# A change to a kernel

A Trainium2 kernel in Tile. Each change is traced through the code before it is run; then its result is given, and at the end why.

## The reference

~~~python
import numpy as np
import jax
import jax.numpy as jnp
def _softmax(x, axis=-1):
    return jax.nn.softmax(x, axis=axis)
def _gelu(x):
    return jax.nn.gelu(x, approximate=True)
def _silu(x):
    return jax.nn.silu(x)
def _sigmoid(x):
    return jax.nn.sigmoid(x)
def _layernorm(x, axis=-1, eps=1e-05):
    m = jnp.mean(x, axis=axis, keepdims=True)
    v = jnp.var(x, axis=axis, keepdims=True)
    return (x - m) / jnp.sqrt(v + eps)
def _scatter_add(tgt, idx, src, axis=0):
    return tgt.at[idx].add(src)
def _segment_sum(src, seg, n):
    return jax.ops.segment_sum(src, seg, n)
kernel_name = 'mk_adaln_ffn_d1_seqx_r4_637a3e'
def setup_inputs(seed: int=0):
    np.random.seed(seed)
    _w = jnp.asarray
    def _rec_inputs():
        import jax
        import jax.numpy as jnp
        _rk = jax.random.key(seed)
        x = -0.000125 + 0.9999 * jax.random.normal(jax.random.fold_in(_rk, 1), (32, 64, 256), jnp.float32)
        _lenS = 64 - jax.random.randint(jax.random.fold_in(_rk, 7), (32,), 0, max(1, 64 // 4) + 1, jnp.int32)
        _lenS2 = 64 - jax.random.randint(jax.random.fold_in(_rk, 8), (32,), 0, max(1, 64 // 4) + 1, jnp.int32)
        cond_1024 = jax.random.uniform(jax.random.fold_in(_rk, 11), (32, 256), jnp.float32, 0.0, 0.999927)
        return (x, cond_1024)
    x, cond_1024 = _rec_inputs()
    def _L0_cond_setup():
        import jax, jax.numpy as jnp
        import numpy as np
        DT = 0.001
        key = jax.random.key(seed)
        k1, k2 = jax.random.split(key)
        inputs = jax.random.normal(k1, (16, 512, 256), dtype=jnp.float32)
        initial_state = jax.random.uniform(k2, (16, 256), dtype=jnp.float32)
        return {'inputs': inputs, 'initial_state': initial_state}
    _L0_cond_all = _L0_cond_setup()
    _L0_cond_in = {k: v for k, v in _L0_cond_all.items() if k in ()}
    del _L0_cond_all
    def _L0_ffn_setup():
        import jax, jax.numpy as jnp
        import numpy as np
        HID, FFN, E, K = (256, 1024, 8, 2)
        CAP_FACTOR = 1.25
        key = jax.random.key(seed)
        k1, k2, k3, k4 = jax.random.split(key, 4)
        B, T = (4, 512)
        x = jax.random.normal(k1, (B, T, HID), dtype=jnp.float32)
        router_w = jax.random.normal(k2, (E, HID), dtype=jnp.float32) * 0.02
        w1 = jax.random.normal(k3, (E, HID, FFN), dtype=jnp.float32) * 0.02
        w2 = jax.random.normal(k4, (E, FFN, HID), dtype=jnp.float32) * 0.02
        return {'x': x, 'router_w': router_w, 'w1': w1, 'w2': w2}
    _L0_ffn_all = _L0_ffn_setup()
    _L0_ffn_in = {k: v for k, v in _L0_ffn_all.items() if k in ('router_w', 'w1', 'w2')}
    del _L0_ffn_all
    return {'x': x, 'cond_1024': cond_1024, 'L0_ffn_router_w': _L0_ffn_in['router_w'], 'L0_ffn_w1': _L0_ffn_in['w1'], 'L0_ffn_w2': _L0_ffn_in['w2']}
def reference(x, cond_1024, L0_ffn_router_w, L0_ffn_w1, L0_ffn_w2):
    import jax
    import jax.numpy as jnp
    def _L0_cond_ref(inputs, initial_state):
        import jax, jax.numpy as jnp
        import numpy as np
        DT = 0.001
        rates = jax.nn.relu(inputs) * DT
        c = initial_state[:, None, :] + jnp.cumsum(rates, axis=1)
        fl = jnp.floor(c)
        prev = jnp.concatenate([jnp.floor(initial_state)[:, None, :], fl[:, :-1, :]], axis=1)
        spikes = fl - prev
        return spikes / DT
    def _L0_ffn_ref(x, router_w, w1, w2):
        import jax, jax.numpy as jnp
        import numpy as np
        HID, FFN, E, K = (256, 1024, 8, 2)
        CAP_FACTOR = 1.25
        B, T, H = x.shape
        N = B * T
        x_flat = x.reshape(N, H)
        C = max(1, int(CAP_FACTOR * N / E * K))
        logits = x_flat @ router_w.T
        probs = jax.nn.softmax(logits, axis=-1)
        top_v, top_i = jax.lax.top_k(probs, K)
        top_v = top_v / jnp.sum(top_v, axis=-1, keepdims=True)
        out = jnp.zeros_like(x_flat)
        for k in range(K):
            eid = top_i[:, k]
            gate = top_v[:, k]
            onehot = jax.nn.one_hot(eid, E, dtype=jnp.int32)
            pos = jnp.take_along_axis(jnp.cumsum(onehot, axis=0), eid[:, None], axis=1)[:, 0] - 1
            keep = pos < C
            slot = jnp.where(keep, eid * C + pos, E * C)
            buf = jnp.zeros((E * C + 1, H), dtype=x.dtype).at[slot].add(x_flat * keep[:, None].astype(x.dtype))
            expert_in = buf[:E * C].reshape(E, C, H)
            h = jax.nn.gelu(jnp.einsum('ech,ehf->ecf', expert_in, w1), approximate=False)
            y = jnp.einsum('ecf,efh->ech', h, w2)
            tok = y.reshape(E * C, H)[jnp.minimum(slot, E * C - 1)]
            out = out + tok * (gate * keep.astype(x.dtype))[:, None]
        return out.reshape(B, T, H)
    x = x + _L0_ffn_ref(_L0_cond_ref(x, cond_1024), L0_ffn_router_w, L0_ffn_w1, L0_ffn_w2)
    return x
_drawn_inputs = setup_inputs
def setup_inputs(seed=0):
    import zlib
    import numpy as np
    out = dict(_drawn_inputs(seed))
    spreads = {}
    factors = {}
    for name, (base, spread) in spreads.items():
        noise = np.random.default_rng([zlib.crc32(name.encode()), seed]).standard_normal(out[name].shape)
        drawn = base * np.exp(spread * noise) if base else spread * noise
        out[name] = jnp.asarray(drawn.astype(out[name].dtype))
    for name, factor in factors.items():
        out[name] = (out[name] * factor).astype(out[name].dtype)
    return out
~~~

## The kernel

This version passes the check below.

~~~python
from contextlib import ExitStack
import concourse.bass as bass
import concourse.tile as tile
from concourse import mybir
from concourse._compat import with_exitstack
from concourse.masks import make_identity, make_upper_triangular
F32 = mybir.dt.float32
I32 = mybir.dt.int32
U32 = mybir.dt.uint32
AF = mybir.ActivationFunctionType
ALU = mybir.AluOpType
AX = mybir.AxisListType
PSUM = bass.MemoryType.PSUM
DT = 0.001
INV_DT = 999.99995
TINY = 2.0**-126
CAP_FACTOR = 1.25
@with_exitstack
def adaln_ffn_kernel(
    ctx: ExitStack,
    tc: tile.TileContext,
    x: bass.AP,
    cond: bass.AP,
    router_w: bass.AP,
    w1: bass.AP,
    w2: bass.AP,
    out: bass.AP,
):
    nc = tc.nc
    P = 128
    B, T, H = x.shape
    E, _, FF = w1.shape
    K = 2
    N = B * T
    NB = N // P
    HC = H // P
    FC = FF // P
    WE = HC * FF
    assert WE == FC * H
    CAP = max(1, int(CAP_FACTOR * N / E * K))
    NT = (K * N + E * (P - 1)) // P
    MAXT = -(-min(K * CAP, N) // P)
    GB = 4
    NG = NB // GB
    BG = GB * P // T
    xf = x.rearrange("b t h -> (b t) h").rearrange("(i p) h -> p i h", p=P)
    of = out.rearrange("b t h -> (b t) h").rearrange("(i p) h -> p i h", p=P)
    const = ctx.enter_context(tc.tile_pool(name="const", bufs=1))
    wpool = ctx.enter_context(tc.tile_pool(name="weights", bufs=1))
    dram = ctx.enter_context(tc.tile_pool(name="dram", bufs=1, space=bass.MemoryType.DRAM))
    x_sb = const.tile([P, NB, H], F32, name="x_sb")
    for g in range(NG):
        nc.sync.dma_start(x_sb[:, g * GB : (g + 1) * GB, :], xf[:, g * GB : (g + 1) * GB, :])
    cond_sb = const.tile([B, H], F32, name="cond_sb")
    nc.scalar.dma_start(cond_sb, cond)
    rw_sb = const.tile([E, H], F32, name="rw_sb")
    nc.scalar.dma_start(rw_sb, router_w)
    w1_sb = wpool.tile([P, E * WE], F32, name="w1_sb")
    w2_sb = wpool.tile([P, E * WE], F32, name="w2_sb")
    for e in range(E):
        nc.sync.dma_start(
            w1_sb[:, e * WE : (e + 1) * WE].rearrange("p (c f) -> p c f", c=HC),
            w1[e].rearrange("(c p) f -> p c f", p=P),
        )
        nc.sync.dma_start(
            w2_sb[:, e * WE : (e + 1) * WE].rearrange("p (c h) -> p c h", c=FC),
            w2[e].rearrange("(c p) h -> p c h", p=P),
        )
    spk_dram = dram.tile([N, H], F32, name="spk_dram")
    y_dram = dram.tile([NT * P, H], F32, name="y_dram")
    ident = const.tile([P, P], F32, name="ident")
    make_identity(nc, ident)
    tri = const.tile([P, P], F32, name="tri")
    make_upper_triangular(nc, tri)
    trib = const.tile([P, P], F32, name="trib")
    make_upper_triangular(nc, trib)
    for j in range(P // T - 1):
        nc.gpsimd.memset(trib[j * T : (j + 1) * T, (j + 1) * T :], 0.0)
    ones = const.tile([P, P], F32, name="ones")
    nc.gpsimd.memset(ones, 1.0)
    def iota_f(name, shape, pattern, base=0, channel_multiplier=0):
        t_i = const.tile(shape, I32, name=name + "_i")
        nc.gpsimd.iota(t_i, pattern=pattern, base=base, channel_multiplier=channel_multiplier)
        t_f = const.tile(shape, F32, name=name)
        nc.vector.tensor_copy(t_f, t_i)
        return t_f
    iota_p = iota_f("iota_p", [P, P], [[1, P]])
    iota_t = iota_f("iota_t", [P, NT], [[1, NT]])
    iota_x = iota_f("iota_x", [P, MAXT], [[P, MAXT]])
    tok_id = iota_f("tok_id", [P, NB], [[P, NB]], channel_multiplier=1)
    rev_e = iota_f("rev_e", [P, E], [[-1, E]], base=E)
    slot_u = const.tile([P, K, NB], U32, name="slot_u")
    gate = const.tile([P, K, NB], F32, name="gate")
    idx_u = const.tile([P, NT], U32, name="idx_u")
    off_i = const.tile([P, NT], I32, name="off_i")
    with ExitStack() as s1:
        big = s1.enter_context(tc.tile_pool(name="big", bufs=1))
        work = s1.enter_context(tc.tile_pool(name="work", bufs=2))
        ps_c = s1.enter_context(tc.tile_pool(name="ps_c", bufs=2, space=PSUM))
        ps_t = s1.enter_context(tc.tile_pool(name="ps_t", bufs=2, space=PSUM))
        ps_1 = s1.enter_context(tc.tile_pool(name="ps_1", bufs=1, space=PSUM))
        initT = big.tile([P, HC, B], F32, name="initT")
        rwT = big.tile([P, HC, E], F32, name="rwT")
        for c in range(HC):
            tp = ps_t.tile([P, 512], F32, tag="tp", name=f"tpi{c}")
            nc.tensor.transpose(tp[:, :B], cond_sb[:, c * P : (c + 1) * P], ident[:B, :B])
            nc.vector.tensor_copy(initT[:, c, :], tp[:, :B])
            tp = ps_t.tile([P, 512], F32, tag="tp", name=f"tpr{c}")
            nc.tensor.transpose(tp[:, :E], rw_sb[:, c * P : (c + 1) * P], ident[:E, :E])
            nc.vector.tensor_copy(rwT[:, c, :], tp[:, :E])
        lg_ps = ps_1.tile([P, NB, E], F32, name="lg_ps")
        for g in range(NG):
            rates = work.tile([P, GB, H], F32, name="rates")
            nc.vector.tensor_scalar(
                rates, x_sb[:, g * GB : (g + 1) * GB, :], 0.0, DT, ALU.max, ALU.mult
            )
            spk = work.tile([P, HC, GB * P], F32, name="spk")
            for c in range(HC):
                cs = ps_c.tile([P, BG, T], F32, name="cs")
                csf = cs.rearrange("p b t -> p (b t)")
                for i in range(GB):
                    nc.tensor.matmul(
                        csf[:, i * P : (i + 1) * P],
                        rates[:, i, c * P : (c + 1) * P],
                        trib,
                        start=True,
                        stop=True,
                    )
                ini = initT[:, c, g * BG : (g + 1) * BG].unsqueeze(2)
                acc = work.tile([P, BG, T + 1], F32, name="acc")
                nc.vector.tensor_copy(acc[:, :, 0:1], ini)
                nc.vector.tensor_tensor(acc[:, :, 1:], cs, ini.to_broadcast([P, BG, T]), ALU.add)
                rnd = work.tile([P, BG, T + 1], I32, name="rnd")
                nc.vector.tensor_copy(rnd, acc)
                above = work.tile([P, BG, T + 1], F32, name="above")
                nc.vector.tensor_tensor(above, rnd, acc, ALU.is_gt)
                fl = acc
                nc.vector.tensor_tensor(fl, rnd, above, ALU.subtract)
                nc.vector.tensor_tensor(
                    spk[:, c, :].rearrange("p (b t) -> p b t", t=T),
                    fl[:, :, 1:],
                    fl[:, :, :T],
                    ALU.subtract,
                )
                nc.scalar.mul(spk[:, c, :], spk[:, c, :], INV_DT)
            spt = work.tile([P, GB, H], F32, name="spt")
            for i in range(GB):
                for c in range(HC):
                    nc.tensor.matmul(
                        lg_ps[:, g * GB + i, :],
                        spk[:, c, i * P : (i + 1) * P],
                        rwT[:, c, :],
                        start=(c == 0),
                        stop=(c == HC - 1),
                    )
                tp = ps_t.tile([P, 512], F32, tag="tp", name=f"tps{g}_{i}")
                for c in range(HC):
                    nc.tensor.transpose(
                        tp[:, c * P : (c + 1) * P], spk[:, c, i * P : (i + 1) * P], ident
                    )
                nc.scalar.copy(spt[:, i, :], tp[:, :H])
            nc.scalar.dma_start(
                spk_dram[g * GB * P : (g + 1) * GB * P, :].rearrange("(i p) h -> p i h", p=P), spt
            )
        def bc(ap, n):
            return ap.unsqueeze(2).to_broadcast([P, ap.shape[1], n])
        pr = big.tile([P, NB, E], F32, name="pr")
        red = big.tile([P, NB], F32, name="red")
        nc.vector.tensor_reduce(red, lg_ps, AX.X, ALU.max)
        nc.vector.tensor_tensor(pr, lg_ps, bc(red, E), ALU.subtract)
        nc.scalar.activation(pr, pr, AF.Exp)
        nc.vector.tensor_reduce(red, pr, AX.X, ALU.add)
        nc.vector.reciprocal(red, red)
        nc.vector.tensor_tensor(pr, pr, bc(red, E), ALU.mult)
        prf = pr.rearrange("p b e -> p (b e)")
        nc.vector.scalar_tensor_tensor(prf, prf, TINY, prf, ALU.is_ge, ALU.mult)
        oh = big.tile([P, K, NB, E], F32, name="oh")
        top = big.tile([P, K, NB], F32, name="top")
        tmp = big.tile([P, NB, E], F32, name="tmp")
        rev_bc = rev_e.unsqueeze(1).to_broadcast([P, NB, E])
        for k in range(K):
            nc.vector.tensor_reduce(top[:, k, :], pr, AX.X, ALU.max)
            nc.vector.tensor_tensor(tmp, pr, bc(top[:, k, :], E), ALU.is_equal)
            nc.vector.tensor_tensor(tmp, tmp, rev_bc, ALU.mult)
            nc.vector.tensor_reduce(red, tmp, AX.X, ALU.max)
            nc.vector.tensor_tensor(oh[:, k], tmp, bc(red, E), ALU.is_equal)
            if k < K - 1:
                ohf = oh[:, k].rearrange("p b e -> p (b e)")
                nc.vector.scalar_tensor_tensor(prf, ohf, -2.0, prf, ALU.mult, ALU.add)
        nc.vector.tensor_tensor(red, top[:, 0, :], top[:, 1, :], ALU.add)
        nc.vector.reciprocal(red, red)
        nc.vector.tensor_tensor(top, top, red.unsqueeze(1).to_broadcast([P, K, NB]), ALU.mult)
        ohf = oh.rearrange("p k b e -> p (k b e)")
        cum_ps = ps_1.tile([P, K * NB * E], F32, name="cum_ps")
        nc.tensor.matmul(cum_ps, tri, ohf, start=True, stop=True)
        tot_ps = ps_1.tile([P, K, NB, E], F32, name="tot_ps")
        nc.tensor.matmul(
            tot_ps.rearrange("p k b e -> p (k b e)"), ones, ohf, start=True, stop=True
        )
        tot = big.tile([P, K, NB, E], F32, name="tot")
        nc.vector.tensor_copy(tot, tot_ps)
        sums = tot
        d = 1
        while d < NB:
            nxt = big.tile([P, K, NB, E], F32, name=f"sums{d}")
            for k in range(K):
                nc.vector.tensor_copy(nxt[:, k, :d], sums[:, k, :d])
                nc.vector.tensor_tensor(nxt[:, k, d:], sums[:, k, d:], sums[:, k, : NB - d], ALU.add)
            sums, d = nxt, 2 * d
        pos = big.tile([P, K, NB, E], F32, name="pos")
        posf = pos.rearrange("p k b e -> p (k b e)")
        nc.vector.tensor_tensor(posf, sums.rearrange("p k b e -> p (k b e)"), tot.rearrange("p k b e -> p (k b e)"), ALU.subtract)
        nc.vector.tensor_tensor(posf, cum_ps, posf, ALU.add)
        nc.vector.tensor_tensor(posf, posf, ohf, ALU.mult)
        place = big.tile([P, K * NB], F32, name="place")
        nc.vector.tensor_reduce(place, pos.rearrange("p k b e -> p (k b) e"), AX.X, ALU.add)
        keep = big.tile([P, K * NB], F32, name="keep")
        nc.vector.tensor_scalar(keep, place, float(CAP), None, ALU.is_le)
        nc.vector.tensor_tensor(
            gate.rearrange("p k b -> p (k b)"), top.rearrange("p k b -> p (k b)"), keep, ALU.mult
        )
        kept = big.tile([P, K, E], F32, name="kept")
        nc.vector.tensor_scalar(kept, sums[:, :, NB - 1, :], float(CAP), None, ALU.min)
        rows = big.tile([P, E], F32, name="rows")
        nc.vector.tensor_tensor(rows, kept[:, 0, :], kept[:, 1, :], ALU.add)
        over = big.tile([P, E, MAXT], F32, name="over")
        nc.vector.tensor_tensor(
            over, bc(rows, MAXT), iota_x.unsqueeze(1).to_broadcast([P, E, MAXT]), ALU.is_gt
        )
        ntile = big.tile([P, E], F32, name="ntile")
        nc.vector.tensor_reduce(ntile, over, AX.X, ALU.add)
        ends = ntile
        d = 1
        while d < E:
            nxt = big.tile([P, E], F32, name=f"ends{d}")
            nc.vector.tensor_copy(nxt[:, :d], ends[:, :d])
            nc.vector.tensor_tensor(nxt[:, d:], ends[:, d:], ends[:, : E - d], ALU.add)
            ends, d = nxt, 2 * d
        base = big.tile([P, K, E], F32, name="base")
        nc.vector.tensor_tensor(base[:, 0, :], ends, ntile, ALU.subtract)
        nc.vector.tensor_scalar(base[:, 0, :], base[:, 0, :], float(P), None, ALU.mult)
        nc.vector.tensor_tensor(base[:, 1, :], base[:, 0, :], kept[:, 0, :], ALU.add)
        past = big.tile([P, NT, E], F32, name="past")
        nc.vector.tensor_tensor(
            past, ends.unsqueeze(1).to_broadcast([P, NT, E]), bc(iota_t, E), ALU.is_le
        )
        texp = big.tile([P, NT], F32, name="texp")
        nc.vector.tensor_reduce(texp, past, AX.X, ALU.add)
        nc.vector.tensor_scalar(off_i, texp, float(E - 1), float(WE), ALU.min, ALU.mult)
        for k in range(K):
            nc.vector.tensor_tensor(
                pos[:, k], oh[:, k], base[:, k, :].unsqueeze(1).to_broadcast([P, NB, E]), ALU.mult
            )
        slot = big.tile([P, K * NB], F32, name="slot")
        nc.vector.tensor_reduce(slot, pos.rearrange("p k b e -> p (k b) e"), AX.X, ALU.add)
        nc.vector.scalar_tensor_tensor(slot, slot, -1.0, place, ALU.add, ALU.add)
        nc.vector.tensor_tensor(slot, slot, keep, ALU.mult)
        slot_f = slot_u.rearrange("p k b -> p (k b)")
        nc.vector.tensor_copy(slot_f, slot)
        part_i = big.tile([P, K * NB], I32, name="part_i")
        nc.vector.tensor_scalar(part_i, slot_f.bitcast(I32), P - 1, None, ALU.bitwise_and)
        part = big.tile([P, K * NB], F32, name="part")
        nc.vector.tensor_copy(part, part_i)
        tl = big.tile([P, K * NB], F32, name="tl")
        nc.vector.tensor_tensor(tl, slot, part, ALU.subtract)
        nc.vector.tensor_scalar(tl, tl, 1.0 / P, 1.0, ALU.mult, ALU.add)
        nc.vector.tensor_tensor(tl, tl, keep, ALU.mult)
        nc.vector.tensor_scalar(tl, tl, -1.0, None, ALU.add)
        hit = big.tile([P, K * NB, NT], F32, name="hit")
        nc.vector.tensor_tensor(
            hit, iota_t.unsqueeze(1).to_broadcast([P, K * NB, NT]), bc(tl, NT), ALU.is_equal
        )
        idx_ps = ps_1.tile([P, NT], F32, name="idx_ps")
        for j in range(K * NB):
            i = j % NB
            sel = work.tile([P, P], F32, name="sel")
            nc.vector.tensor_scalar(
                sel, iota_p, part[:, j : j + 1], tok_id[:, i : i + 1], ALU.is_equal, ALU.mult
            )
            nc.tensor.matmul(
                idx_ps, sel, hit[:, j, :], start=(j == 0), stop=(j == K * NB - 1)
            )
        nc.vector.tensor_copy(idx_u, idx_ps)
    with ExitStack() as s2:
        xp = s2.enter_context(tc.tile_pool(name="xp", bufs=4))
        hp = s2.enter_context(tc.tile_pool(name="hp", bufs=2))
        yp = s2.enter_context(tc.tile_pool(name="yp", bufs=3))
        ps_x = s2.enter_context(tc.tile_pool(name="ps_x", bufs=1, space=PSUM))
        ps_h = s2.enter_context(tc.tile_pool(name="ps_h", bufs=3, space=PSUM))
        ps_ht = s2.enter_context(tc.tile_pool(name="ps_ht", bufs=2, space=PSUM))
        ps_y = s2.enter_context(tc.tile_pool(name="ps_y", bufs=2, space=PSUM))
        def first(t):
            xg = xp.tile([P, H], F32, name="xg")
            nc.gpsimd.indirect_dma_start(
                out=xg,
                out_offset=None,
                in_=spk_dram[:, :],
                in_offset=bass.IndirectOffsetOnAxis(ap=idx_u[:, t : t + 1], axis=0),
            )
            off = nc.values_load(
                off_i[0:1, t : t + 1],
                engines=[mybir.EngineType.PE],
                min_val=0,
                max_val=(E - 1) * WE,
                skip_runtime_bounds_check_because="the expert's index is clamped to E - 1",
            )
            xt_ps = ps_x.tile([P, HC, P], F32, name="xt_ps")
            for c in range(HC):
                nc.tensor.transpose(xt_ps[:, c, :], xg[:, c * P : (c + 1) * P], ident)
            xt = xp.tile([P, HC, P], F32, name="xt")
            nc.vector.tensor_copy(xt, xt_ps)
            h = hp.tile([P, FF], F32, name="h")
            for f in range(FF // 512):
                h_ps = ps_h.tile([P, 512], F32, name="h_ps")
                for c in range(HC):
                    nc.tensor.matmul(
                        h_ps,
                        xt[:, c, :],
                        w1_sb[:, bass.ds(off + (c * FF + f * 512), 512)],
                        start=(c == 0),
                        stop=(c == HC - 1),
                    )
                nc.scalar.activation(h[:, f * 512 : (f + 1) * 512], h_ps, AF.Gelu)
            return t, off, h
        def second(t, off, h):
            ht = hp.tile([P, FC, P], F32, name="ht")
            for f in range(FF // 512):
                ht_ps = ps_ht.tile([P, 4, P], F32, name="ht_ps")
                for j in range(4):
                    fc = 4 * f + j
                    nc.tensor.transpose(ht_ps[:, j, :], h[:, fc * P : (fc + 1) * P], ident)
                nc.vector.tensor_copy(ht[:, 4 * f : 4 * f + 4, :], ht_ps)
            y_ps = ps_y.tile([P, H], F32, name="y_ps")
            for fc in range(FC):
                nc.tensor.matmul(
                    y_ps,
                    ht[:, fc, :],
                    w2_sb[:, bass.ds(off + fc * H, H)],
                    start=(fc == 0),
                    stop=(fc == FC - 1),
                )
            y = yp.tile([P, H], F32, name="y")
            nc.scalar.copy(y, y_ps)
            nc.sync.dma_start(y_dram[t * P : (t + 1) * P, :], y)
        pending = None
        for t in range(NT):
            nxt = first(t)
            if pending is not None:
                second(*pending)
            pending = nxt
        second(*pending)
    with tc.tile_pool(name="op", bufs=4) as op:
        for i in range(NB):
            acc = x_sb[:, i, :]
            for k in range(K):
                yk = op.tile([P, H], F32, tag=f"yk{k}", name=f"yk{k}_{i}")
                nc.gpsimd.indirect_dma_start(
                    out=yk,
                    out_offset=None,
                    in_=y_dram[:, :],
                    in_offset=bass.IndirectOffsetOnAxis(ap=slot_u[:, k, i : i + 1], axis=0),
                )
                res = op.tile([P, H], F32, tag=f"res{k}", name=f"res{k}_{i}")
                nc.vector.scalar_tensor_tensor(
                    res, yk, gate[:, k, i : i + 1], acc, ALU.mult, ALU.add
                )
                acc = res
            nc.sync.dma_start(of[:, i, :], acc)
_INS = ["x", "cond_1024", "L0_ffn_router_w", "L0_ffn_w1", "L0_ffn_w2"]
_OUTS = [((32, 64, 256), "float32")]
def kernel(**inputs):
    import numpy as _np
    import concourse.bacc as _bacc
    import concourse.tile as _tile
    from concourse import mybir as _mybir
    from concourse.bass_utils import run_bass_kernel_spmd as _run
    nc = _bacc.Bacc("TRN2", target_bir_lowering=False, num_devices=1)
    arrays, args = {}, []
    for name in _INS:
        a = _np.ascontiguousarray(inputs[name])
        arrays[f"in_{name}_dram"] = a
        args.append(nc.dram_tensor(f"in_{name}_dram", a.shape, _mybir.dt.from_np(a.dtype), kind="ExternalInput").ap())
    for i, (shape, dtype) in enumerate(_OUTS):
        dt = _mybir.dt.from_np(_np.dtype(dtype))
        args.append(nc.dram_tensor(f"out_{i}_dram", shape, dt, kind="ExternalOutput").ap())
    with _tile.TileContext(nc) as tc:
        adaln_ffn_kernel(tc, *args)
    r = _run(nc, [arrays], core_ids=[0])
    got = tuple(r.results[0][f"out_{i}_dram"] for i in range(len(_OUTS)))
    return got[0]
~~~

## The check

Each version is built for the chip and then run in the instruction-level simulator with its race detector on. The run must end, and the outputs must be finite and agree with the reference within bounds. A version can fail by a data race, a semaphore race, a deadlock, NaN or inf, wrong values, a read of memory that it has not written, or a refusal by the build. The simulator fills memory that was never written with NaN and refuses most reads of bytes that still belong to an earlier tile. Tile gives a tile its slot at its first write; tiles of one tag take their slots in the order in which the code first writes them, while other ready work may be reordered; a deadlock over slots is found when the kernel is built.

## Change 1, to the kernel above

~~~diff
--- before.py
+++ after.py
@@ -39,7 +39,7 @@
     assert WE == FC * H
     CAP = max(1, int(CAP_FACTOR * N / E * K))
     NT = (K * N + E * (P - 1)) // P
-    MAXT = -(-min(K * CAP, N) // P)
+    MAXT = -(-N // P)
     GB = 4
     NG = NB // GB
     BG = GB * P // T
@@ -93,6 +93,8 @@
     gate = const.tile([P, K, NB], F32, name="gate")
     idx_u = const.tile([P, NT], U32, name="idx_u")
     off_i = const.tile([P, NT], I32, name="off_i")
+    live = const.tile([P, NB], F32, name="live")
+    more_i = const.tile([P, 1], I32, name="more_i")
     with ExitStack() as s1:
         big = s1.enter_context(tc.tile_pool(name="big", bufs=1))
         work = s1.enter_context(tc.tile_pool(name="work", bufs=2))
@@ -159,6 +161,9 @@
                         tp[:, c * P : (c + 1) * P], spk[:, c, i * P : (i + 1) * P], ident
                     )
                 nc.scalar.copy(spt[:, i, :], tp[:, :H])
+            nc.vector.tensor_reduce(
+                live[:, g * GB : (g + 1) * GB], spt, AX.X, ALU.max, apply_absolute_value=True
+            )
             nc.scalar.dma_start(
                 spk_dram[g * GB * P : (g + 1) * GB * P, :].rearrange("(i p) h -> p i h", p=P), spt
             )
@@ -190,37 +195,48 @@
         nc.vector.tensor_tensor(red, top[:, 0, :], top[:, 1, :], ALU.add)
         nc.vector.reciprocal(red, red)
         nc.vector.tensor_tensor(top, top, red.unsqueeze(1).to_broadcast([P, K, NB]), ALU.mult)
-        ohf = oh.rearrange("p k b e -> p (k b e)")
-        cum_ps = ps_1.tile([P, K * NB * E], F32, name="cum_ps")
-        nc.tensor.matmul(cum_ps, tri, ohf, start=True, stop=True)
-        tot_ps = ps_1.tile([P, K, NB, E], F32, name="tot_ps")
+        V = 2
+        nc.vector.tensor_scalar(live, live, 0.0, None, ALU.is_gt)
+        ohv = big.tile([P, V, K, NB, E], F32, name="ohv")
+        nc.vector.tensor_copy(ohv[:, 0].rearrange("p k b e -> p (k b e)"), oh.rearrange("p k b e -> p (k b e)"))
+        for k in range(K):
+            nc.vector.tensor_tensor(ohv[:, 1, k], oh[:, k], bc(live, E), ALU.mult)
+        ohvf = ohv.rearrange("p v k b e -> p (v k b e)")
+        cum_ps = ps_1.tile([P, V * K * NB * E], F32, name="cum_ps")
+        nc.tensor.matmul(cum_ps, tri, ohvf, start=True, stop=True)
+        tot_ps = ps_1.tile([P, V * K, NB, E], F32, name="tot_ps")
         nc.tensor.matmul(
-            tot_ps.rearrange("p k b e -> p (k b e)"), ones, ohf, start=True, stop=True
-        )
-        tot = big.tile([P, K, NB, E], F32, name="tot")
+            tot_ps.rearrange("p k b e -> p (k b e)"), ones, ohvf, start=True, stop=True
+        )
+        tot = big.tile([P, V * K, NB, E], F32, name="tot")
         nc.vector.tensor_copy(tot, tot_ps)
         sums = tot
         d = 1
+        other = [big.tile([P, V * K, NB, E], F32, name=f"sums{i}") for i in range(2)]
         while d < NB:
-            nxt = big.tile([P, K, NB, E], F32, name=f"sums{d}")
-            for k in range(K):
-                nc.vector.tensor_copy(nxt[:, k, :d], sums[:, k, :d])
+            nxt = other[0]
+            other.reverse()
+            nc.vector.tensor_copy(nxt[:, :, :d], sums[:, :, :d])
+            for k in range(V * K):
                 nc.vector.tensor_tensor(nxt[:, k, d:], sums[:, k, d:], sums[:, k, : NB - d], ALU.add)
             sums, d = nxt, 2 * d
-        pos = big.tile([P, K, NB, E], F32, name="pos")
-        posf = pos.rearrange("p k b e -> p (k b e)")
+        pos = big.tile([P, V, K * NB, E], F32, name="pos")
+        posf = pos.rearrange("p v b e -> p (v b e)")
         nc.vector.tensor_tensor(posf, sums.rearrange("p k b e -> p (k b e)"), tot.rearrange("p k b e -> p (k b e)"), ALU.subtract)
         nc.vector.tensor_tensor(posf, cum_ps, posf, ALU.add)
-        nc.vector.tensor_tensor(posf, posf, ohf, ALU.mult)
-        place = big.tile([P, K * NB], F32, name="place")
-        nc.vector.tensor_reduce(place, pos.rearrange("p k b e -> p (k b) e"), AX.X, ALU.add)
-        keep = big.tile([P, K * NB], F32, name="keep")
-        nc.vector.tensor_scalar(keep, place, float(CAP), None, ALU.is_le)
+        nc.vector.tensor_tensor(posf, posf, ohvf, ALU.mult)
+        place = big.tile([P, V, K * NB], F32, name="place")
+        nc.vector.tensor_reduce(
+            place.rearrange("p v b -> p (v b)"), pos.rearrange("p v b e -> p (v b) e"), AX.X, ALU.add
+        )
+        keep = big.tile([P, K, NB], F32, name="keep")
+        keepf = keep.rearrange("p k b -> p (k b)")
+        nc.vector.tensor_scalar(keepf, place[:, 0], float(CAP), None, ALU.is_le)
+        nc.vector.tensor_tensor(keep, keep, live.unsqueeze(1).to_broadcast([P, K, NB]), ALU.mult)
         nc.vector.tensor_tensor(
-            gate.rearrange("p k b -> p (k b)"), top.rearrange("p k b -> p (k b)"), keep, ALU.mult
-        )
-        kept = big.tile([P, K, E], F32, name="kept")
-        nc.vector.tensor_scalar(kept, sums[:, :, NB - 1, :], float(CAP), None, ALU.min)
+            gate.rearrange("p k b -> p (k b)"), top.rearrange("p k b -> p (k b)"), keepf, ALU.mult
+        )
+        kept = sums[:, K:, NB - 1, :]
         rows = big.tile([P, E], F32, name="rows")
         nc.vector.tensor_tensor(rows, kept[:, 0, :], kept[:, 1, :], ALU.add)
         over = big.tile([P, E, MAXT], F32, name="over")
@@ -236,6 +252,7 @@
             nc.vector.tensor_copy(nxt[:, :d], ends[:, :d])
             nc.vector.tensor_tensor(nxt[:, d:], ends[:, d:], ends[:, : E - d], ALU.add)
             ends, d = nxt, 2 * d
+        nc.vector.tensor_scalar(more_i, ends[:, E - 1 : E], float(E), 0.0, ALU.subtract, ALU.max)
         base = big.tile([P, K, E], F32, name="base")
         nc.vector.tensor_tensor(base[:, 0, :], ends, ntile, ALU.subtract)
         nc.vector.tensor_scalar(base[:, 0, :], base[:, 0, :], float(P), None, ALU.mult)
@@ -247,14 +264,15 @@
         texp = big.tile([P, NT], F32, name="texp")
         nc.vector.tensor_reduce(texp, past, AX.X, ALU.add)
         nc.vector.tensor_scalar(off_i, texp, float(E - 1), float(WE), ALU.min, ALU.mult)
+        slots = big.tile([P, K, NB, E], F32, name="slots")
         for k in range(K):
             nc.vector.tensor_tensor(
-                pos[:, k], oh[:, k], base[:, k, :].unsqueeze(1).to_broadcast([P, NB, E]), ALU.mult
+                slots[:, k], oh[:, k], base[:, k, :].unsqueeze(1).to_broadcast([P, NB, E]), ALU.mult
             )
         slot = big.tile([P, K * NB], F32, name="slot")
-        nc.vector.tensor_reduce(slot, pos.rearrange("p k b e -> p (k b) e"), AX.X, ALU.add)
-        nc.vector.scalar_tensor_tensor(slot, slot, -1.0, place, ALU.add, ALU.add)
-        nc.vector.tensor_tensor(slot, slot, keep, ALU.mult)
+        nc.vector.tensor_reduce(slot, slots.rearrange("p k b e -> p (k b) e"), AX.X, ALU.add)
+        nc.vector.scalar_tensor_tensor(slot, slot, -1.0, place[:, 1], ALU.add, ALU.add)
+        nc.vector.tensor_tensor(slot, slot, keepf, ALU.mult)
         slot_f = slot_u.rearrange("p k b -> p (k b)")
         nc.vector.tensor_copy(slot_f, slot)
         part_i = big.tile([P, K * NB], I32, name="part_i")
@@ -264,21 +282,25 @@
         tl = big.tile([P, K * NB], F32, name="tl")
         nc.vector.tensor_tensor(tl, slot, part, ALU.subtract)
         nc.vector.tensor_scalar(tl, tl, 1.0 / P, 1.0, ALU.mult, ALU.add)
-        nc.vector.tensor_tensor(tl, tl, keep, ALU.mult)
+        nc.vector.tensor_tensor(tl, tl, keepf, ALU.mult)
         nc.vector.tensor_scalar(tl, tl, -1.0, None, ALU.add)
-        hit = big.tile([P, K * NB, NT], F32, name="hit")
-        nc.vector.tensor_tensor(
-            hit, iota_t.unsqueeze(1).to_broadcast([P, K * NB, NT]), bc(tl, NT), ALU.is_equal
-        )
         idx_ps = ps_1.tile([P, NT], F32, name="idx_ps")
         for j in range(K * NB):
             i = j % NB
+            if i == 0:
+                hit = big.tile([P, NB, NT], F32, tag="hit", name=f"hit{j}")
+                nc.vector.tensor_tensor(
+                    hit,
+                    iota_t.unsqueeze(1).to_broadcast([P, NB, NT]),
+                    bc(tl[:, j : j + NB], NT),
+                    ALU.is_equal,
+                )
             sel = work.tile([P, P], F32, name="sel")
             nc.vector.tensor_scalar(
                 sel, iota_p, part[:, j : j + 1], tok_id[:, i : i + 1], ALU.is_equal, ALU.mult
             )
             nc.tensor.matmul(
-                idx_ps, sel, hit[:, j, :], start=(j == 0), stop=(j == K * NB - 1)
+                idx_ps, sel, hit[:, i, :], start=(j == 0), stop=(j == K * NB - 1)
             )
         nc.vector.tensor_copy(idx_u, idx_ps)
     with ExitStack() as s2:
@@ -342,30 +364,44 @@
             y = yp.tile([P, H], F32, name="y")
             nc.scalar.copy(y, y_ps)
             nc.sync.dma_start(y_dram[t * P : (t + 1) * P, :], y)
-        pending = None
-        for t in range(NT):
-            nxt = first(t)
-            if pending is not None:
-                second(*pending)
-            pending = nxt
-        second(*pending)
-    with tc.tile_pool(name="op", bufs=4) as op:
-        for i in range(NB):
-            acc = x_sb[:, i, :]
-            for k in range(K):
-                yk = op.tile([P, H], F32, tag=f"yk{k}", name=f"yk{k}_{i}")
-                nc.gpsimd.indirect_dma_start(
-                    out=yk,
-                    out_offset=None,
-                    in_=y_dram[:, :],
-                    in_offset=bass.IndirectOffsetOnAxis(ap=slot_u[:, k, i : i + 1], axis=0),
-                )
-                res = op.tile([P, H], F32, tag=f"res{k}", name=f"res{k}_{i}")
-                nc.vector.scalar_tensor_tensor(
-                    res, yk, gate[:, k, i : i + 1], acc, ALU.mult, ALU.add
-                )
-                acc = res
-            nc.sync.dma_start(of[:, i, :], acc)
+        def ffn(tiles):
+            pending = None
+            for t in tiles:
+                nxt = first(t)
+                if pending is not None:
+                    second(*pending)
+                pending = nxt
+            second(*pending)
+        ffn(range(E))
+        more = nc.values_load(
+            more_i[0:1, 0:1],
+            min_val=0,
+            max_val=NT - E,
+            skip_runtime_bounds_check_because="it is clamped from below, and no expert's rows exceed its tokens",
+        )
+        op = s2.enter_context(tc.tile_pool(name="op", bufs=4))
+        def combine(y_rows):
+            for i in range(NB):
+                acc = x_sb[:, i, :]
+                for k in range(K):
+                    yk = op.tile([P, H], F32, tag=f"yk{k}", name=f"yk{k}")
+                    nc.gpsimd.indirect_dma_start(
+                        out=yk,
+                        out_offset=None,
+                        in_=y_rows,
+                        in_offset=bass.IndirectOffsetOnAxis(ap=slot_u[:, k, i : i + 1], axis=0),
+                    )
+                    res = op.tile([P, H], F32, tag=f"res{k}", name=f"res{k}")
+                    nc.vector.scalar_tensor_tensor(
+                        res, yk, gate[:, k, i : i + 1], acc, ALU.mult, ALU.add
+                    )
+                    acc = res
+                nc.sync.dma_start(of[:, i, :], acc)
+        with tc.If(more > 0) as rest:
+            ffn(range(E, NT))
+            combine(y_dram[:, :])
+        with rest.Else():
+            combine(y_dram[: E * P, :])
 _INS = ["x", "cond_1024", "L0_ffn_router_w", "L0_ffn_w1", "L0_ffn_w2"]
 _OUTS = [((32, 64, 256), "float32")]
 def kernel(**inputs):
~~~

### Trace

1. Hunks in order.
- `MAXT` goes from 10 to 16, which resizes `iota_x` and `over`.
- New const tiles `live` [128,16] F32 and `more_i` [128,1] I32.
- A VectorE reduce of `spt` into `live`, per group.
- `oh` is doubled into `ohv` (V=2). `cum_ps` and `tot_ps` become 512 wide, and `sums` ping-pongs over two tiles.
- `place` has a V axis, `keep` is masked by `live`, and `kept` is a view of `sums`.
- `more_i` is computed from `ends`, and `slots` replaces the reuse of `pos`.
- `hit` is split in two under tag "hit", bufs=1.
- The FFN runs 8 tiles, then an If/Else runs the remaining 31 or none. `combine` moves inside both arms, with pool `op` inside `s2`.

2. Constants. N=2048, NB=16, CAP=640, WE=2048, and NT=(4096+1016)//128=39. A token picks an expert in only one of its two rounds, so an expert's rows are at most 2048, which is 16 tiles. MAXT=16 therefore covers the now uncapped `kept`. The total of tiles is at most 39, and `NT - E`=31 bounds `more`.

3. `live`. `spt[:, i, :]` is filled by ScalarE copies of the transposes, so row p is token (g*4+i)*128+p. The reduce over X of [128,4,256] gives [128,4] into `live[:, g*4:(g+1)*4]`. Trips g=0 and g=3 write columns 0..3 and 12..15, so all 16 are written before `is_gt`. The spikes are integers times 999.99995, and transposing with the identity leaves zeros as zero. A dead row is exactly a zero row. Its gelu is 0 and its y is 0, so gate 0 matches the reference.

4. PSUM. `cum_ps` is 2*2*16*8=512 fp32, which is 2048 bytes. That is exactly one bank, the limit the Trainium skill gives for one matmul. Stage 1 has ps_c 2, ps_t 2 and ps_1 4 banks (lg, cum, tot, idx), so 8. Stage 2 has 1+3+2+2=8. Neither exceeds 8.

5. SBUF in bytes, sizes rounded to 32.
- Weights: 131072.
- Const: x_sb 16384, cond and rw 2048, four 128-square tiles 2048, iota_p pair 1024, iota_t pair 320, iota_x pair 128, tok_id pair 128, rev_e pair 64, slot_u and gate 256, idx_u and off_i 320, live 64, more_i 32. Sum 22816.
- Big: initT 256, rwT 64, pr 512, red 64, oh 1024, top 128, tmp 512, ohv 2048, tot 2048, two sums 4096, pos 2048, place 256, keep 128, rows 32, over 512, ntile 32, ends 96, base 64, past 1248, texp 160, slots 1024, four of 128 for 512, hit 2496. Sum 19360.
- Work: 2*(4096+4096+3*2080+4096+512)=38080.
- Total 211328. The Trainium skill's SBUF page gives about 208 KiB usable, so about 1,500 bytes remain. It fits, closely.
- Stage 2: 153888 + xp 8192 + hp 16384 + yp 3072 + op 16384 = 197920.

6. Does the ping-pong overwrite something still needed? d=1: `tot` to sums0. d=2: sums0 to sums1. d=4: sums1 to sums0. d=8: sums0 to sums1. Source and destination always differ and `tot` is never a destination, so `sums - tot` is the exclusive prefix. `kept` views sums1, which nothing writes afterwards. Each `nxt` is fully written: `[:, :, :d]` by the copy, `d:` for all four k.

7. Index order. `ohv` flattens as (v k b e) and `tot` as (V*K) b e, so `sums[:, K:, NB-1, :]` is v=1, both rounds, the live counts. `pos` as [P,V,32,8] matches in memory. `posf` has one PSUM input, `cum_ps`, and one SBUF input, which is legal.

8. Capacity. `keep` uses `place[:,0]` (all tokens) against 640, then `live`. Dead tokens tie on experts 0 and 1 and still consume capacity, as in the reference. A kept live token's slot is base + `place[:,1]` - 1. Could slots collide, since `kept` is uncapped? `place[:,1]` is at most the live count, and round 1 starts at base0 + `kept[:,0,:]`, so they are disjoint. A dropped live token leaves a hole whose idx sums to 0, a valid row.

9. `hit`. At j=0 the first tile is written and matmuls j=0..15 read `hit[:, 0..15]`. At j=16 the second tile takes the single slot after matmul 15 is done. Nothing in trips 0..15 needs the second tile, so no cycle forms. `bc(tl[:, 16:32], NT)` picks round 1's columns, and `hit[:, i, :]` agrees with i=j%16. The chain start at j=0 and stop at j=31 are unchanged.

10. `more_i` = max(ends[7]-8, 0), a small integer cast to I32, written by VectorE on all partitions. `values_load` without `engines` must supply every engine that branches. Its default is not printed; the printed branch offers no contradiction.

11. Which arm runs? Per step a channel crosses with probability near 0.0004, so with 256 channels about a tenth of tokens are live. That is roughly 200 tokens and 50 rows per expert over two rounds, below 128. Each expert takes about one tile, so `more` is 0 and Else is the likely arm.

12. Else. Does it read unwritten rows of `y_dram`? `ffn(range(E))` writes rows 0..1023, and the view is `y_dram[: E * P, :]`. With at most 8 tiles, kept slots are below 1024. Dead slots are 0 with gate 0, and row 0 is finite because tile 0 is always computed. Tiles with no rows clamp `off_i` to expert 7 and gather token 0. In the If arm all 39 tiles are written before the gather of the whole tensor.

13. Slots at the branch. `second(*pending)` flushes inside `ffn`, so no tile of xp, hp or yp stays open across the If. Tags yk0, yk1, res0, res1 have four slots, and each tile is consumed within its own trip or the next k. `Else` directly follows the If. Both arms write `of`, but only one executes. Registers `off` are loaded and used in the same arm.

14. Weighing. Arithmetic, indices, banks and unwritten memory close. The riskiest new access is the gather in Else from a partly written `y_dram`; the `y_dram[: E * P, :]` slice closes it. What remains open is the SBUF margin of about 1,500 bytes and the builder's handling of two arms sharing pool tags. No printed line shows either failing, so a pass is forecast.

Verdict before the run: it passes the check (chance of passing: 80 in 100).

### Result

The version passed the check. It also gave the right result on a Trainium2 chip.

## Why change 1 passed

A near version produced NaN or inf:

~~~text
output 0 (32, 64, 256): relative error nan (under 2e-2 is asked for); farthest at (0, 0, 0): nan for -2.442336320877075; 524288 of 524288 elements are not finite
~~~

From that version to this one:

~~~diff
--- before.py
+++ after.py
@@ -381,4 +381,26 @@
         )
         op = s2.enter_context(tc.tile_pool(name="op", bufs=4))
+        def combine(y_rows):
+            for i in range(NB):
+                acc = x_sb[:, i, :]
+                for k in range(K):
+                    yk = op.tile([P, H], F32, tag=f"yk{k}", name=f"yk{k}")
+                    nc.gpsimd.indirect_dma_start(
+                        out=yk,
+                        out_offset=None,
+                        in_=y_rows,
+                        in_offset=bass.IndirectOffsetOnAxis(ap=slot_u[:, k, i : i + 1], axis=0),
+                    )
+                    res = op.tile([P, H], F32, tag=f"res{k}", name=f"res{k}")
+                    nc.vector.scalar_tensor_tensor(
+                        res, yk, gate[:, k, i : i + 1], acc, ALU.mult, ALU.add
+                    )
+                    acc = res
+                nc.sync.dma_start(of[:, i, :], acc)
+        with tc.If(more > 0) as rest:
+            ffn(range(E, NT))
+            combine(y_dram[:, :])
+        with rest.Else():
+            combine(y_dram[: E * P, :])
 _INS = ["x", "cond_1024", "L0_ffn_router_w", "L0_ffn_w1", "L0_ffn_w2"]
 _OUTS = [((32, 64, 256), "float32")]
~~~

The easiest place to break was the end of the kernel. The stores to `out` now sit inside a runtime branch, and in one arm `y_dram` is only partly written.

With `more` at 0, only `ffn(range(E))` has run, so rows 0 to 1023 of `y_dram` exist. `with rest.Else():` calls `combine(y_dram[: E * P, :])`, which gathers only from those rows. Live kept slots lie below 1024 when there are at most 8 tiles. All others are multiplied to slot 0, a finite row with gate 0. In the other arm `ffn(range(E, NT))` fills the remaining 31 tiles before the whole tensor is gathered. Each arm stores all 16 blocks through `nc.sync.dma_start(of[:, i, :], acc)`.

The near version lacks `combine` and both arms. It opens `op` and ends there, so nothing writes `of`. The message fits: 32*64*256 = 524288, and 524288 of 524288 elements are not finite.

The deciding rule comes from the check's description: memory never written holds NaN. The code shows that the near version has no store to the output.

The trace in hindsight. The forecast was right. Step 12 decided it: the Else arm reads only rows that `ffn(range(E))` wrote. Step 13 adds that one arm executes and both write `of`.

The recount gives 22816, 19360 and 38080 bytes, 211328 in total with the weights, about 1,500 below the roughly 212,800 usable. Stage 2 gives 197920, and `cum_ps` fills 2048 bytes.

Step 10 rested on the unprinted default engines of `values_load`. Step 11's "roughly 200 tokens" is an estimate, so which arm ran is likely Else but not shown. The result settles the doubts about space and about two arms sharing pool tags at build. The arm not taken is not run on these inputs.

To carry over. When the final stores move into a runtime If/Else, check that every arm writes the whole output, and that each arm's gather is bounded to the scratch rows written before it on that path.
